# Two-pass raw-engine kernel: gated tanh state-space layer and Fourier-weight layer with two layer norms, with a chunked fixed-point scan between the passes

A Trainium2 kernel in raw Bass, reviewed for correctness before it was run.

## The reference

~~~python
import numpy as np
import jax
import jax.numpy as jnp
def _softmax(x, axis=-1):
    return jax.nn.softmax(x, axis=axis)
def _gelu(x):
    return jax.nn.gelu(x, approximate=True)
def _silu(x):
    return jax.nn.silu(x)
def _sigmoid(x):
    return jax.nn.sigmoid(x)
def _layernorm(x, axis=-1, eps=1e-05):
    m = jnp.mean(x, axis=axis, keepdims=True)
    v = jnp.var(x, axis=axis, keepdims=True)
    return (x - m) / jnp.sqrt(v + eps)
def _scatter_add(tgt, idx, src, axis=0):
    return tgt.at[idx].add(src)
def _segment_sum(src, seg, n):
    return jax.ops.segment_sum(src, seg, n)
kernel_name = 'mk_seq_postln_d1_jaxref_r2_901146'
def setup_inputs(seed: int=0):
    np.random.seed(seed)
    _w = jnp.asarray
    def _L0_attn_setup():
        import jax, jax.numpy as jnp
        import numpy as np
        BATCH, SEQ, D_MODEL, D_STATE = (8, 2048, 512, 16)
        LN_EPS = 1e-05
        key = jax.random.key(seed)
        ks = jax.random.split(key, 8)
        lin = lambda k, i, o: jax.random.normal(k, (i, o), jnp.float32) * (1.0 / np.sqrt(i))
        return {'x': jax.random.normal(ks[0], (BATCH, SEQ, D_MODEL), jnp.float32), 'ln_gamma': jnp.ones((D_MODEL,), jnp.float32), 'ln_beta': jnp.zeros((D_MODEL,), jnp.float32), 'A': jax.random.normal(ks[1], (D_STATE, D_STATE), jnp.float32) * 0.01, 'C': jax.random.normal(ks[2], (D_STATE, D_MODEL), jnp.float32) * 0.01, 'w_delta': lin(ks[3], D_MODEL, D_STATE), 'b_delta': jnp.zeros((D_STATE,), jnp.float32), 'w_in': lin(ks[4], D_MODEL, D_STATE), 'b_in': jnp.zeros((D_STATE,), jnp.float32), 'w_gate': lin(ks[5], D_MODEL, D_MODEL), 'b_gate': jnp.zeros((D_MODEL,), jnp.float32)}
    _L0_attn_in = _L0_attn_setup()
    def _L0_ffn_setup():
        import jax, jax.numpy as jnp
        import numpy as np
        B, N, D = (4, 1024, 512)
        SPARSITY = 0.01
        key = jax.random.key(seed)
        k1, k2, k3 = jax.random.split(key, 3)
        x = jax.random.normal(k1, (B, N, D), dtype=jnp.float32)
        spatial = jax.random.normal(k2, (D, D), dtype=jnp.float32) * 0.02
        freq = jnp.fft.fft(spatial, axis=-1)
        k = int(D * SPARSITY)
        mag = jnp.abs(freq)
        kth = jax.lax.top_k(mag, k)[0][:, -1:]
        w_sparse = jnp.where(mag >= kth, freq, 0.0 + 0j)
        bias = jax.random.normal(k3, (D,), dtype=jnp.float32) * 0.01
        return {'x': x, 'w_freq_real': jnp.real(w_sparse).astype(jnp.float32), 'w_freq_imag': jnp.imag(w_sparse).astype(jnp.float32), 'bias': bias}
    _L0_ffn_in = _L0_ffn_setup()
    _d = {'L0_attn_x': _L0_attn_in['x'], 'L0_attn_ln_gamma': _L0_attn_in['ln_gamma'], 'L0_attn_ln_beta': _L0_attn_in['ln_beta'], 'L0_attn_A': _L0_attn_in['A'], 'L0_attn_C': _L0_attn_in['C'], 'L0_attn_w_delta': _L0_attn_in['w_delta'], 'L0_attn_b_delta': _L0_attn_in['b_delta'], 'L0_attn_w_in': _L0_attn_in['w_in'], 'L0_attn_b_in': _L0_attn_in['b_in'], 'L0_attn_w_gate': _L0_attn_in['w_gate'], 'L0_attn_b_gate': _L0_attn_in['b_gate'], 'L0_ffn_w_freq_real': _L0_ffn_in['w_freq_real'], 'L0_ffn_w_freq_imag': _L0_ffn_in['w_freq_imag'], 'L0_ffn_bias': _L0_ffn_in['bias']}
    _x0 = _d['L0_attn_x']
    _d['L0_attn_x'] = jax.random.normal(jax.random.fold_in(jax.random.key(seed), 1), (8, 2048, 512), dtype=_x0.dtype)
    del _x0
    return _d
def reference(L0_attn_x, L0_attn_ln_gamma, L0_attn_ln_beta, L0_attn_A, L0_attn_C, L0_attn_w_delta, L0_attn_b_delta, L0_attn_w_in, L0_attn_b_in, L0_attn_w_gate, L0_attn_b_gate, L0_ffn_w_freq_real, L0_ffn_w_freq_imag, L0_ffn_bias):
    def _L0_attn_ref(x, ln_gamma, ln_beta, A, C, w_delta, b_delta, w_in, b_in, w_gate, b_gate):
        import jax, jax.numpy as jnp
        import numpy as np
        BATCH, SEQ, D_MODEL, D_STATE = (8, 2048, 512, 16)
        LN_EPS = 1e-05
        mu = jnp.mean(x, axis=-1, keepdims=True)
        var = jnp.var(x, axis=-1, keepdims=True)
        xn = (x - mu) / jnp.sqrt(var + LN_EPS) * ln_gamma + ln_beta
        delta = jax.nn.sigmoid(jnp.einsum('btd,ds->bts', xn, w_delta) + b_delta)
        B_t = jnp.einsum('btd,ds->bts', xn, w_in) + b_in
        gate = jax.nn.sigmoid(jnp.einsum('btd,de->bte', xn, w_gate) + b_gate)
        def step(h, inp):
            d_t, b_t = inp
            h_new = jnp.tanh(h * d_t @ A + b_t)
            return (h_new, h_new)
        h0 = jnp.zeros((x.shape[0], A.shape[0]), x.dtype)
        _, hs = jax.lax.scan(step, h0, (jnp.swapaxes(delta, 0, 1), jnp.swapaxes(B_t, 0, 1)))
        y = jnp.swapaxes(jnp.einsum('tbs,se->tbe', hs, C), 0, 1) * gate
        return y + x
    def _L0_ffn_ref(x, w_freq_real, w_freq_imag, bias):
        import jax, jax.numpy as jnp
        import numpy as np
        B, N, D = (4, 1024, 512)
        SPARSITY = 0.01
        w = jax.lax.complex(w_freq_real, w_freq_imag)
        x_freq = jnp.fft.fft(x, axis=-1)
        y_freq = jnp.einsum('bnd,do->bno', x_freq, w)
        y = jnp.real(jnp.fft.ifft(y_freq, axis=-1))
        return y + bias
    x = L0_attn_x
    x = _layernorm(x + _L0_attn_ref(x, L0_attn_ln_gamma, L0_attn_ln_beta, L0_attn_A, L0_attn_C, L0_attn_w_delta, L0_attn_b_delta, L0_attn_w_in, L0_attn_b_in, L0_attn_w_gate, L0_attn_b_gate), axis=-1)
    x = _layernorm(x + _L0_ffn_ref(x, L0_ffn_w_freq_real, L0_ffn_w_freq_imag, L0_ffn_bias), axis=-1)
    return x
_drawn_inputs = setup_inputs
def setup_inputs(seed=0):
    import zlib
    import numpy as np
    out = dict(_drawn_inputs(seed))
    spreads = {'L0_attn_ln_gamma': (1.0, 0.6),
     'L0_attn_ln_beta': (0.0, 0.8),
     'L0_attn_b_delta': (0.0, 2.0),
     'L0_attn_b_in': (0.0, 2.0),
     'L0_attn_b_gate': (0.0, 2.0)}
    factors = {'L0_attn_A': 64.0,
     'L0_attn_C': 7.912,
     'L0_attn_w_delta': 64.0,
     'L0_attn_w_in': 7.979,
     'L0_attn_w_gate': 8.0,
     'L0_ffn_bias': 8.0}
    for name, (base, spread) in spreads.items():
        noise = np.random.default_rng([zlib.crc32(name.encode()), seed]).standard_normal(out[name].shape)
        drawn = base * np.exp(spread * noise) if base else spread * noise
        out[name] = jnp.asarray(drawn.astype(out[name].dtype))
    for name, factor in factors.items():
        out[name] = (out[name] * factor).astype(out[name].dtype)
    return out
~~~

## The kernel

A first version; none has passed the check yet.

The kernel walks the 16384 rows twice in tiles of 128. The first pass normalises, projects to gate, delta and input, and spills the gate to DRAM. The Fourier layer is folded into one real 512x512 matrix, and the recurrence runs as 16-step chunks in parallel, for two rounds and, if the chunk ends still change, for 128. The second pass applies states and gate, both layer norms and the folded matrix. Wide products use fp16 high/low splits with power-of-two scales, and every cross-engine dependency is an explicit semaphore count.

~~~python
from contextlib import ExitStack
import numpy as np
import concourse.bass as bass
from concourse import mybir
P = 128
BATCH, SEQ, D = 8, 2048, 512
STATE = 16
KT = D // P
GROUPS = 4
GROUP_ROWS = BATCH * SEQ // GROUPS
QUADS = GROUP_ROWS // P
TILES = QUADS * GROUPS
OCTETS = TILES // 8
HALF = D // 2 + 1
CHUNK = 16
LANES = GROUP_ROWS // CHUNK
BATCH_LANES = SEQ // CHUNK
LN_EPS = 1e-5
SPLIT_TOP = 2.0 ** 14
ROW_SCALE = 2.0 ** 11
STATE_SCALE = 2.0 ** 14
ALU = mybir.AluOpType
ACT = mybir.ActivationFunctionType
F32 = mybir.dt.float32
F16 = mybir.dt.float16
I32 = mybir.dt.int32
AX = mybir.AxisListType
ABSMAX = bass.bass_isa.ReduceOp.absmax
C_IDENT, C_SELECT, C_MASK, C_LOROW, C_WIDTH = 0, P, 2 * P, 2 * P + GROUPS, 2 * P + GROUPS + 1
def exists(n):
    return not isinstance(n, int) or 0 <= n < TILES
def before(n, k):
    return not isinstance(n, int) or n >= k
def run_slots(engine, first, last, slot):
    for n in range(first, 8):
        slot(n, n % 8, n // 8)
    with engine.Fori(1, OCTETS - 1) as v:
        for k in range(8):
            slot(v * 8 + k, k, v)
    for n in range(TILES - 8, last + 1):
        slot(n, n % 8, n // 8)
def build(nc, x, gamma, beta, A, C, w_delta, b_delta, w_in, b_in, w_gate, b_gate, w_re, w_im,
          ffn_bias, consts, dft, out, gate_dram):
    ctx = ExitStack()
    with ctx:
        def sb(name, shape, dt=F32):
            return ctx.enter_context(nc.sbuf_tensor(name, shape, dt))
        def sem(name):
            return ctx.enter_context(nc.semaphore(name))
        x_sb = sb("x_sb", [P, 2, GROUPS, D])
        gate_sb = sb("gate_sb", [P, 2, GROUPS, D])
        out_sb = sb("out_sb", [P, 2, GROUPS, D])
        norm_sb = sb("norm_sb", [P, 4, D])
        hi_sb = sb("hi_sb", [P, 2, KT, P], F16)
        lo_sb = sb("lo_sb", [P, 2, KT, P], F16)
        gsum_sb = sb("gsum_sb", [P, 2, D])
        wg_raw = sb("wg_raw", [P, KT, D])
        wg_fold = sb("wg_fold", [P, KT, D])
        m_sb, w_sb, zb_sb = wg_fold, wg_fold, wg_raw
        wg_hi = sb("wg_hi", [P, KT, D], F16)
        wg_lo = sb("wg_lo", [P, KT, D], F16)
        wp_raw = sb("wp_raw", [P, KT, 2, STATE])
        wp_rep = sb("wp_rep", [P, KT, GROUPS, 2 * STATE])
        wp_fold = sb("wp_fold", [P, KT, 2 * STATE])
        wp_hi = sb("wp_hi", [P, KT, 2 * STATE], F16)
        wp_lo = sb("wp_lo", [P, KT, 2 * STATE], F16)
        gamma_sb = sb("gamma_sb", [P, KT])
        beta_sb = sb("beta_sb", [P, KT])
        beta_rep = sb("beta_rep", [P, KT, P])
        bias_row = sb("bias_row", [1, 2, D])
        ones_sb = sb("ones_sb", [P, P])
        gbias_sb = sb("gbias_sb", [P, D])
        fbias_sb = sb("fbias_sb", [P, D])
        zb_in = sb("zb_in", [P, 1])
        zbias = sb("zbias", [P, 1])
        cst = sb("cst", [P, C_WIDTH])
        ident = cst[:, C_IDENT:C_IDENT + P]
        select = cst[:, C_SELECT:C_SELECT + P]
        scan_a = sb("scan_a", [P, P])
        c_rep = sb("c_rep", [P, D])
        c_hi = sb("c_hi", [P, D], F16)
        c_lo = sb("c_lo", [P, D], F16)
        cg_hi = sb("cg_hi", [P, GROUPS, D], F16)
        cg_lo = sb("cg_lo", [P, GROUPS, D], F16)
        amax = sb("amax", [P, 4])
        amax_all = sb("amax_all", [P, 4])
        amax_pos = sb("amax_pos", [P, 4])
        pow2 = sb("pow2", [P, 4])
        pow2_inv = sb("pow2_inv", [P, 4])
        scale = sb("scale", [P, 4])
        unscale = sb("unscale", [P, 4])
        zrow = sb("zrow", [P, P])
        z_sb = sb("z_sb", [P, GROUP_ROWS])
        del_sb = sb("del_sb", [P, GROUP_ROWS])
        h_sb = sb("h_sb", [P, GROUP_ROWS])
        h16 = sb("h16", [P, GROUP_ROWS], F16)
        hd = sb("hd", [P, LANES])
        hd_first = sb("hd_first", [P, LANES])
        ends = sb("ends", [P, LANES])
        differ = sb("differ", [P, LANES])
        n_differ = sb("n_differ", [P, 1])
        flag = sb("flag", [1, 1], I32)
        w_re_sb = sb("w_re_sb", [P, KT, D])
        w_im_sb = sb("w_im_sb", [P, KT, D])
        cos_sb = sb("cos_sb", [P, KT, HALF])
        sin_sb = sb("sin_sb", [P, KT, HALF])
        even_sb = sb("even_sb", [P, 2, 2, HALF])
        pt_sb = out_sb[:, 0]
        qt_sb = out_sb[:, 1]
        m_split = w_re_sb[:].bitcast(F16)
        m_hi, m_lo = m_split[:, :, 0:D], m_split[:, :, D:2 * D]
        bn = sb("bn", [P, 4, 6])
        mv = sb("mv", [P, 4, 2])
        veps = sb("veps", [P, 4])
        rstd = sb("rstd", [P, 4])
        c_eps = sb("c_eps", [P, 1])
        c_eps4 = sb("c_eps4", [P, 1])
        c_half = sb("c_half", [P, 1])
        wsum = sb("wsum", [P, 4])
        negmu = sb("negmu", [P, 4])
        vsum = sb("vsum", [P, 4])
        var2 = sb("var2", [P, 4])
        rnorm2 = sb("rnorm2", [P, 4])
        rstd2 = sb("rstd2", [P, 4])
        c_mean = sb("c_mean", [P, 1])
        c_epsd = sb("c_epsd", [P, 1])
        c_rootd = sb("c_rootd", [P, 1])
        nbias2 = sb("nbias2", [P, 4])
        bank = [ctx.enter_context(nc.psum_tensor(f"bank{i}", [P, 512], F32)) for i in range(8)]
        ps_t, ps_g, ps_z, ps_x, ps_y = bank[0:2], bank[2:4], bank[4:6], bank[6], bank[4:6]
        def tiles_of(t):
            return t.rearrange("(g u p) d -> u p g d", g=GROUPS, p=P)
        x_v, out_v, gate_v = tiles_of(x), tiles_of(out), tiles_of(gate_dram)
        s_wa = sem("weights_loaded")
        s_wb = sem("fourier_loaded")
        s_pool_const = sem("pool_constants")
        s_dve = sem("dve_step")
        s_amax = sem("amax_ready")
        s_amax_all = sem("amax_reduced")
        s_brep = sem("beta_replicated")
        s_bias_mm = sem("bias_products")
        s_wready = sem("weights_split")
        s_xl = [sem(f"x_loaded{i}") for i in range(2)]
        s_gst = [sem(f"gate_stored{i}") for i in range(2)]
        s_bn = sem("a_bn")
        s_aggr = sem("a_variance")
        s_veps = sem("a_variance_eps")
        s_rstd = sem("a_rstd")
        s_norm = sem("a_norm")
        s_t = sem("a_transposed")
        s_hi = sem("a_hi")
        s_lo = sem("a_lo")
        s_gate = sem("a_gate_products")
        s_proj = sem("a_projections")
        s_gsum = sem("a_gate_logits")
        s_gsig = sem("a_gate")
        s_zrow = sem("a_zrow")
        s_zt = sem("a_z_transposed")
        s_del = sem("a_delta")
        s_z = sem("a_z")
        s_e_mm = sem("m_products")
        s_even = sem("m_even_copied")
        s_pq = sem("m_pq")
        s_u_mm = sem("m_products2")
        s_u = sem("m_u_copied")
        s_m = sem("m_ready")
        s_msplit = sem("m_split")
        s_hd = sem("scan_hd")
        s_pre = sem("scan_pre")
        s_h = sem("scan_h")
        s_cmp = sem("scan_compared")
        s_cnt = sem("scan_counted")
        s_flag = sem("scan_flag")
        s_dscan = sem("scan_dve")
        s_h16 = sem("h16_ready")
        s_bx = [sem(f"b_x_loaded{i}") for i in range(2)]
        s_bg = [sem(f"b_gate_loaded{i}") for i in range(2)]
        s_bst = [sem(f"b_stored{i}") for i in range(2)]
        s_y = sem("b_y")
        s_gy = sem("b_gated")
        s_v = sem("b_v")
        s_bbn = sem("b_bn")
        s_baggr = sem("b_variance")
        s_bveps = sem("b_variance_eps")
        s_brstd = sem("b_rstd")
        s_bnorm = sem("b_norm")
        s_bt = sem("b_transposed")
        s_bhi = sem("b_hi")
        s_blo = sem("b_lo")
        s_f = sem("b_ffn_products")
        s_zb = sem("b_residual")
        s_w = sem("b_w")
        s_negmu = sem("b_negmu")
        s_sq = sem("b_squares")
        s_var2 = sem("b_var2")
        s_rnorm2 = sem("b_rnorm2")
        s_rstd2 = sem("b_rstd2")
        s_nb2 = sem("b_nbias2")
        s_out = sem("b_out")
        block = ctx.enter_context(nc.Block())
        N_WA = [0]
        @block.sync
        def _(sp):
            def load_x(u, par, loaded):
                sp.dma_start(x_sb[:, par], x_v[u]).then_inc(loaded[par], 16)
            def first_pass(u, par, v):
                if not isinstance(u, int) or u + 2 < QUADS:
                    sp.wait_ge(s_norm, (u + 1) * 4)
                    load_x(u + 2, par, s_xl)
                sp.wait_ge(s_gsig, (u + 1) * 4)
                sp.dma_start(gate_v[u], gate_sb[:, par]).then_inc(s_gst[par], 16)
            load_x(0, 0, s_xl)
            load_x(1, 1, s_xl)
            with sp.Fori(0, OCTETS - 1) as v:
                first_pass(v * 2, 0, v)
                first_pass(v * 2 + 1, 1, v)
            first_pass(QUADS - 2, 0, OCTETS - 1)
            first_pass(QUADS - 1, 1, OCTETS - 1)
            def load_b(u, par):
                load_x(u, par, s_bx)
                sp.dma_start(gate_sb[:, par], gate_v[u]).then_inc(s_bg[par], 16)
            def second_pass(u, par):
                if not isinstance(u, int) or u + 2 < QUADS:
                    sp.wait_ge(s_bnorm, (u + 1) * 4)
                    load_b(u + 2, par)
                sp.wait_ge(s_out, (u + 1) * 4)
                sp.dma_start(out_v[u], out_sb[:, par]).then_inc(s_bst[par], 16)
            sp.wait_ge(s_norm, TILES)
            sp.wait_ge(s_gst[0], 16 * OCTETS)
            sp.wait_ge(s_gst[1], 16 * OCTETS)
            load_b(0, 0)
            load_b(1, 1)
            with sp.Fori(0, OCTETS - 1) as v:
                second_pass(v * 2, 0)
                second_pass(v * 2 + 1, 1)
            second_pass(QUADS - 2, 0)
            second_pass(QUADS - 1, 1)
            sp.wait_ge(s_bst[0], 16 * OCTETS)
            sp.wait_ge(s_bst[1], 16 * OCTETS)
        WA_LOADS = [
            (wg_raw[:], w_gate.rearrange("(t p) n -> p t n", p=P)),
            (wp_raw[:, :, 0, :], w_delta.rearrange("(t p) n -> p t n", p=P)),
            (wp_raw[:, :, 1, :], w_in.rearrange("(t p) n -> p t n", p=P)),
            (gamma_sb[:], gamma),
            (beta_sb[:], beta),
            (bias_row[0:1, 0, :], b_gate.rearrange("(a n) -> a n", a=1)),
            (bias_row[0:1, 1, :], ffn_bias.rearrange("(a n) -> a n", a=1)),
            (cst[:], consts),
        ]
        for g in range(GROUPS):
            p0, p1 = g * 2 * STATE, g * 2 * STATE + STATE
            WA_LOADS += [
                (zb_in[p0:p0 + STATE, :], b_delta.rearrange("(n a) -> n a", a=1)),
                (zb_in[p1:p1 + STATE, :], b_in.rearrange("(n a) -> n a", a=1)),
                (c_rep[p0:p0 + STATE, :], C),
                (c_rep[p1:p1 + STATE, :], C),
            ]
        SCAN_A_LOADS = [(scan_a[g * 32:g * 32 + STATE, g * 32 + r * STATE:g * 32 + (r + 1) * STATE], A)
                        for g in range(GROUPS) for r in range(2)]
        WB_LOADS = [
            (w_re_sb[:], w_re.rearrange("(t p) n -> p t n", p=P)),
            (w_im_sb[:], w_im.rearrange("(t p) n -> p t n", p=P)),
            (cos_sb[:], dft[0].rearrange("(t p) n -> p t n", p=P)),
            (sin_sb[:], dft[1].rearrange("(t p) n -> p t n", p=P)),
        ]
        @block.scalar
        def _(act):
            for dst, src in WA_LOADS:
                act.dma_start(dst, src).then_inc(s_wa, 16)
            act.wait_ge(s_pool_const, 1)
            for dst, src in SCAN_A_LOADS + WB_LOADS:
                act.dma_start(dst, src).then_inc(s_wb, 16)
            def hi(n, k):
                act.wait_ge(s_t, n + 1)
                if before(n, 2):
                    act.wait_ge(s_proj, n - 1)
                nc.scalar.activation(hi_sb[:, k % 2], ps_t[k % 2][:], ACT.Copy,
                                     scale=ROW_SCALE).then_inc(s_hi, 1)
            def sigmoid_gate(n, k, v):
                act.wait_ge(s_gsum, n + 1)
                if k % 4 == 0 and before(n, 8):
                    act.wait_ge(s_gst[k // 4], v * 16)
                nc.scalar.activation(gate_sb[:, k // 4, k % 4], gsum_sb[:, k % 2],
                                     ACT.Sigmoid).then_inc(s_gsig, 1)
            def delta(u):
                act.wait_ge(s_zt, u + 1)
                nc.scalar.activation(del_sb[:, bass.ts(u, P)], ps_x[:, 0:P], ACT.Sigmoid,
                                     bias=zbias[:], scale=unscale[:, 1:2]).then_inc(s_del, 1)
            act.wait_ge(s_wready, 1)
            def slot(n, k, v):
                if exists(n + 1):
                    hi(n + 1, k + 1)
                if exists(n - 2):
                    sigmoid_gate(n - 2, (k - 2) % 8, v if k >= 2 else v - 1)
                if k % 4 == 2 and exists(n - 4):
                    delta(v * 2 + k // 4 - 1)
            run_slots(act, -1, TILES + 2, slot)
            for i in range(KT):
                act.wait_ge(s_e_mm, i + 1)
                if i >= 2:
                    act.wait_ge(s_pq, i - 1)
                b = bank[4 * (i % 2):4 * (i % 2) + 4]
                nc.scalar.activation(even_sb[:, i % 2, 0], b[0][:, 0:HALF], ACT.Copy)
                nc.scalar.activation(even_sb[:, i % 2, 1], b[2][:, 0:HALF], ACT.Copy).then_inc(s_even, 1)
            for i in range(KT):
                act.wait_ge(s_u_mm, i + 1)
                act.wait_ge(s_pq, KT)
                if i >= 2:
                    act.wait_ge(s_m, i - 1)
                nc.scalar.activation(even_sb[:, i % 2, 0], bank[2 * (i % 2)][:, 0:HALF], ACT.Copy,
                                     scale=1.0 / D).then_inc(s_u, 1)
            def scan_round(r):
                for s in range(CHUNK):
                    act.wait_ge(s_pre, r * CHUNK + s + 1)
                    nc.scalar.activation(h_sb[:, s::CHUNK], bank[s % 2][:, 0:LANES],
                                         ACT.Tanh).then_inc(s_h, 1)
            scan_round(0)
            scan_round(1)
            act.wait_ge(s_flag, 1)
            changed = act.value_load(flag[0:1, 0:1])
            with act.If(changed > 0):
                with act.Fori(2, BATCH_LANES) as r:
                    scan_round(r)
            def b_hi(n, k):
                act.wait_ge(s_bt, n + 1)
                if before(n, 2):
                    act.wait_ge(s_f, n - 1)
                nc.scalar.activation(hi_sb[:, k % 2], ps_t[k % 2][:], ACT.Copy,
                                     scale=ROW_SCALE).then_inc(s_bhi, 1)
            def squares(n, k):
                act.wait_ge(s_negmu, n + 1)
                nc.scalar.activation(gsum_sb[:, 0], w_sb[:, k % 4], ACT.Square, bias=negmu[:, k % 4:k % 4 + 1],
                                     accum_out=vsum[:, k % 4:k % 4 + 1]).then_inc(s_sq, 1)
            def result(n, k, v):
                act.wait_ge(s_nb2, n + 1)
                if k % 4 == 0 and before(n, 8):
                    act.wait_ge(s_bst[k // 4], v * 16)
                nc.scalar.activation(out_sb[:, k // 4, k % 4], w_sb[:, k % 4], ACT.Identity,
                                     bias=nbias2[:, k % 4:k % 4 + 1],
                                     scale=rstd2[:, k % 4:k % 4 + 1]).then_inc(s_out, 1)
            def slot(n, k, v):
                if exists(n + 1):
                    b_hi(n + 1, k + 1)
                if exists(n - 1):
                    squares(n - 1, (k - 1) % 8)
                if exists(n - 2):
                    result(n - 2, (k - 2) % 8, v if k >= 2 else v - 1)
            run_slots(act, -1, TILES + 1, slot)
        @block.gpsimd
        def _(pool):
            pool.memset(scan_a[:], 0.0).then_inc(s_pool_const, 1)
            pool.memset(c_eps[:], LN_EPS)
            pool.memset(c_eps4[:], LN_EPS / 4)
            pool.memset(c_mean[:], -1.0 / D)
            pool.memset(c_epsd[:], LN_EPS * D)
            pool.memset(c_rootd[:], float(np.sqrt(D)))
            pool.memset(c_half[:], -0.5).then_inc(s_pool_const, 1)
            pool.wait_ge(s_pool_const, 2)
            pool.wait_ge(s_amax, 1)
            pool.partition_all_reduce(amax_all[:, 0:3], amax[:, 0:3], P, ABSMAX).then_inc(s_amax_all, 1)
            def rstd_of(n, k, var_ready, veps_ready, rstd_ready, eps):
                c = slice(k % 4, k % 4 + 1)
                pool.wait_ge(var_ready, n + 1)
                pool.tensor_tensor(veps[:, c], mv[:, k % 4, 1:2], eps[:], ALU.add).then_inc(veps_ready, 1)
                pool.wait_ge(veps_ready, n + 1)
                pool.tensor_tensor(rstd[:, c], veps[:, c], c_half[:], ALU.pow).then_inc(rstd_ready, 1)
            def slot(n, k, v):
                if exists(n + 3):
                    rstd_of(n + 3, (k + 3) % 8, s_aggr, s_veps, s_rstd, c_eps)
            run_slots(pool, -3, TILES - 4, slot)
            pool.wait_ge(s_amax, 2)
            pool.partition_all_reduce(amax_all[:, 3:4], amax[:, 3:4], P, ABSMAX).then_inc(s_amax_all, 1)
            def residual(n, k, v):
                pool.wait_ge(s_gy, n + 1)
                if k % 4 == 0:
                    pool.wait_ge(s_bx[k // 4], v * 16 + 16)
                pool.tensor_tensor(x_sb[:, k // 4, k % 4], x_sb[:, k // 4, k % 4],
                                   gate_sb[:, k // 4, k % 4], ALU.add).then_inc(s_v, 1)
            def add_bias(n, k):
                pool.wait_ge(s_bnorm, n + 1)
                if before(n, 4):
                    pool.wait_ge(s_w, n - 3)
                pool.tensor_tensor(zb_sb[:, k % 4], norm_sb[:, k % 4], fbias_sb[:],
                                   ALU.add).then_inc(s_zb, 1)
            def minus_mean(n, k):
                c = slice(k % 4, k % 4 + 1)
                pool.wait_ge(s_w, n + 1)
                pool.tensor_tensor(negmu[:, c], wsum[:, c], c_mean[:], ALU.mult).then_inc(s_negmu, 1)
            def scale_and_bias(n, k):
                c = slice(k % 4, k % 4 + 1)
                pool.wait_ge(s_sq, n + 1)
                pool.tensor_tensor(var2[:, c], vsum[:, c], c_epsd[:], ALU.add).then_inc(s_var2, 1)
                pool.wait_ge(s_var2, n + 1)
                pool.tensor_tensor(rnorm2[:, c], var2[:, c], c_half[:], ALU.pow).then_inc(s_rnorm2, 1)
                pool.wait_ge(s_rnorm2, n + 1)
                pool.tensor_tensor(rstd2[:, c], rnorm2[:, c], c_rootd[:], ALU.mult).then_inc(s_rstd2, 1)
                pool.wait_ge(s_rstd2, n + 1)
                pool.tensor_tensor(nbias2[:, c], negmu[:, c], rstd2[:, c], ALU.mult).then_inc(s_nb2, 1)
            def slot(n, k, v):
                if exists(n - 1):
                    minus_mean(n - 1, (k - 1) % 8)
                if exists(n + 3):
                    rstd_of(n + 3, (k + 3) % 8, s_baggr, s_bveps, s_brstd, c_eps4)
                if exists(n + 2):
                    add_bias(n + 2, (k + 2) % 8)
                if exists(n - 1):
                    scale_and_bias(n - 1, (k - 1) % 8)
                if exists(n + 4):
                    residual(n + 4, (k + 4) % 8, v if k < 4 else v + 1)
            run_slots(pool, -4, TILES, slot)
        @block.vector
        def _(dve):
            steps = [0]
            def wait_own(instruction):
                steps[0] += 1
                instruction.then_inc(s_dve, 1)
                dve.wait_ge(s_dve, steps[0])
            nc.vector.memset(ones_sb[:], 1.0)
            nc.vector.memset(hd_first[:], 0.0)
            dve.wait_ge(s_wa, 16 * len(WA_LOADS))
            for t in range(KT):
                nc.vector.tensor_copy(wp_rep[:, t].rearrange("p g s -> p g s"),
                                      wp_raw[:, t:t + 1].rearrange("p t a s -> p t (a s)")
                                      .to_broadcast([P, GROUPS, 2 * STATE]))
            for t in range(KT):
                last = nc.vector.tensor_scalar(beta_rep[:, t], ident, 0.0, beta_sb[:, t:t + 1],
                                               ALU.mult, ALU.add)
            last.then_inc(s_brep, 1)
            for t in range(KT):
                nc.vector.tensor_scalar(wg_fold[:, t], wg_raw[:, t], gamma_sb[:, t:t + 1], None, ALU.mult)
                last = nc.vector.tensor_scalar(wp_fold[:, t], wp_raw[:, t].rearrange("p a s -> p (a s)"),
                                               gamma_sb[:, t:t + 1], None, ALU.mult)
            wait_own(last)
            nc.vector.tensor_reduce(amax[:, 0:1], wg_fold[:].rearrange("p t n -> p (t n)"), AX.X,
                                    ALU.max, apply_absolute_value=True)
            nc.vector.tensor_reduce(amax[:, 1:2], wp_fold[:].rearrange("p t n -> p (t n)"), AX.X,
                                    ALU.max, apply_absolute_value=True)
            nc.vector.tensor_reduce(amax[:, 2:3], c_rep[:], AX.X, ALU.max,
                                    apply_absolute_value=True).then_inc(s_amax, 1)
            def scales(a, b):
                wait_own(nc.vector.tensor_scalar(amax_pos[:, a:b], amax_all[:, a:b], 1e-30, None, ALU.max))
                wait_own(nc.vector.tensor_scalar(pow2[:, a:b].bitcast(I32), amax_pos[:, a:b].bitcast(I32),
                                                 0x7F800000, None, ALU.bitwise_and))
                wait_own(nc.vector.reciprocal(pow2_inv[:, a:b], pow2[:, a:b]))
                wait_own(nc.vector.tensor_scalar(unscale[:, a:b], pow2[:, a:b],
                                                 1.0 / (SPLIT_TOP * ROW_SCALE), None, ALU.mult))
                if a == 0:
                    nc.vector.tensor_scalar(unscale[:, 2:3], pow2[:, 2:3],
                                            0.5 / (SPLIT_TOP * STATE_SCALE), None, ALU.mult)
                wait_own(nc.vector.tensor_scalar(scale[:, a:b], pow2_inv[:, a:b], SPLIT_TOP, None, ALU.mult))
            def split(high, low, src, m):
                wait_own(nc.vector.tensor_scalar(high, src, scale[:, m:m + 1], None, ALU.mult))
                wait_own(nc.vector.scalar_tensor_tensor(low, src, scale[:, m:m + 1], high, ALU.mult,
                                                        ALU.subtract))
            dve.wait_ge(s_amax_all, 1)
            scales(0, 3)
            split(wg_hi[:], wg_lo[:], wg_fold[:], 0)
            split(wp_hi[:], wp_lo[:], wp_fold[:], 1)
            split(c_hi[:], c_lo[:], c_rep[:], 2)
            for g in range(GROUPS):
                mask = cst[:, C_MASK + g:C_MASK + g + 1]
                nc.vector.tensor_scalar(cg_hi[:, g], c_hi[:], mask, None, ALU.mult)
                nc.vector.tensor_scalar(cg_lo[:, g], c_lo[:], mask, None, ALU.mult)
            dve.wait_ge(s_bias_mm, 1)
            nc.vector.tensor_tensor(zbias[:], bank[2][:, 0:1], zb_in[:], ALU.add)
            nc.vector.tensor_copy(gbias_sb[:], bank[0][:])
            wait_own(nc.vector.tensor_copy(fbias_sb[:], bank[1][:]))
            nc.vector.sem_inc(s_wready, 1)
            def aggregate(n, k, aggr_done):
                nc.vector.bn_aggr(mv[:, k % 4], bn[:, k % 4]).then_inc(aggr_done, 1)
            def a_statistics(n, k, v):
                if k % 4 == 0:
                    dve.wait_ge(s_xl[k // 4], v * 16 + 16)
                nc.vector.bn_stats(bn[:, k % 4], x_sb[:, k // 4, k % 4]).then_inc(s_bn, 1)
            def a_normalise(n, k):
                dve.wait_ge(s_rstd, n + 1)
                if before(n, 4):
                    dve.wait_ge(s_t, n - 3)
                nc.vector.tensor_scalar(norm_sb[:, k % 4], x_sb[:, k // 4, k % 4], mv[:, k % 4, 0:1],
                                        rstd[:, k % 4:k % 4 + 1], ALU.subtract,
                                        ALU.mult).then_inc(s_norm, 1)
            def low_half(n, k, hi_done, lo_done):
                dve.wait_ge(hi_done, n + 1)
                nc.vector.scalar_tensor_tensor(lo_sb[:, k % 2].rearrange("p t r -> p (t r)"), ps_t[k % 2][:],
                                               ROW_SCALE, hi_sb[:, k % 2].rearrange("p t r -> p (t r)"),
                                               ALU.mult, ALU.subtract).then_inc(lo_done, 1)
            def gate_logits(n, k):
                dve.wait_ge(s_gate, n + 1)
                if before(n, 2):
                    dve.wait_ge(s_gsig, n - 1)
                nc.vector.scalar_tensor_tensor(gsum_sb[:, k % 2], ps_g[k % 2][:], unscale[:, 0:1],
                                               gbias_sb[:], ALU.mult, ALU.add).then_inc(s_gsum, 1)
            def copy_zrow(u, q, v):
                dve.wait_ge(s_proj, (u + 1) * 4)
                if before(u, 1):
                    dve.wait_ge(s_zt, u)
                nc.vector.tensor_copy(zrow[:], ps_z[q % 2][:, 0:P]).then_inc(s_zrow, 1)
            def copy_z(u):
                dve.wait_ge(s_del, u + 1)
                nc.vector.tensor_scalar(z_sb[:, bass.ts(u, P)], ps_x[:, 0:P], unscale[:, 1:2], zbias[:],
                                        ALU.mult, ALU.add).then_inc(s_z, 1)
            def slot(n, k, v):
                if exists(n + 1):
                    low_half(n + 1, k + 1, s_hi, s_lo)
                if k % 4 == 0 and exists(n - 4):
                    copy_zrow(v * 2 + k // 4 - 1, k // 4 + 1, v)
                if k % 4 == 2 and exists(n - 4):
                    copy_z(v * 2 + k // 4 - 1)
                if exists(n - 1):
                    gate_logits(n - 1, (k - 1) % 8)
                if exists(n + 3):
                    a_statistics(n + 3, (k + 3) % 8, v if k < 5 else v + 1)
                if exists(n + 3):
                    dve.wait_ge(s_bn, n + 4)
                if exists(n + 2):
                    a_normalise(n + 2, (k + 2) % 8)
                if exists(n + 3):
                    aggregate(n + 3, (k + 3) % 8, s_aggr)
            run_slots(dve, -3, TILES + 2, slot)
            for i in range(KT):
                dve.wait_ge(s_even, i + 1)
                b = bank[4 * (i % 2):4 * (i % 2) + 4]
                even, odd, even2, odd2 = even_sb[:, i % 2, 0], b[1], even_sb[:, i % 2, 1], b[3]
                nc.vector.tensor_tensor(pt_sb[:, i, 0:HALF], even[:, 0:HALF], odd[:, 0:HALF], ALU.add)
                nc.vector.tensor_tensor(pt_sb[:, i, HALF:D], even[:, HALF - 2:0:-1],
                                        odd[:, HALF - 2:0:-1], ALU.subtract)
                nc.vector.tensor_tensor(qt_sb[:, i, 0:HALF], even2[:, 0:HALF], odd2[:, 0:HALF], ALU.subtract)
                nc.vector.tensor_tensor(qt_sb[:, i, HALF:D], even2[:, HALF - 2:0:-1],
                                        odd2[:, HALF - 2:0:-1], ALU.add).then_inc(s_pq, 1)
            for i in range(KT):
                dve.wait_ge(s_u, i + 1)
                even, odd = even_sb[:, i % 2, 0], bank[2 * (i % 2) + 1]
                nc.vector.scalar_tensor_tensor(m_sb[:, i, 0:HALF], odd[:, 0:HALF], -1.0 / D,
                                               even[:, 0:HALF], ALU.mult, ALU.add)
                nc.vector.scalar_tensor_tensor(m_sb[:, i, HALF:D], odd[:, HALF - 2:0:-1], 1.0 / D,
                                               even[:, HALF - 2:0:-1], ALU.mult, ALU.add).then_inc(s_m, 1)
            dve.wait_ge(s_m, KT)
            nc.vector.tensor_reduce(amax[:, 3:4], m_sb[:].rearrange("p t n -> p (t n)"), AX.X,
                                    ALU.max, apply_absolute_value=True).then_inc(s_amax, 1)
            dve.wait_ge(s_amax_all, 2)
            scales(3, 4)
            split(m_hi, m_lo, m_sb[:], 3)
            nc.vector.sem_inc(s_msplit, 1)
            dve.wait_ge(s_del, QUADS)
            last_step = h_sb[:, CHUNK - 1::CHUNK]
            def scan_round(r, k0):
                if not (isinstance(r, int) and r == 0):
                    dve.wait_ge(s_h, k0)
                    nc.vector.tensor_copy(ends[:], last_step)
                    for b in range(2):
                        a, z = b * BATCH_LANES, (b + 1) * BATCH_LANES
                        last = nc.vector.tensor_tensor(
                            hd_first[:, a + 1:z], h_sb[:, a * CHUNK + CHUNK - 1:(z - 1) * CHUNK:CHUNK],
                            del_sb[:, (a + 1) * CHUNK:z * CHUNK:CHUNK], ALU.mult)
                    last.then_inc(s_hd, 1)
                for s in range(1, CHUNK):
                    dve.wait_ge(s_h, k0 + s)
                    nc.vector.tensor_tensor(hd[:], h_sb[:, s - 1::CHUNK], del_sb[:, s::CHUNK],
                                            ALU.mult).then_inc(s_hd, 1)
                if not (isinstance(r, int) and r == 0):
                    dve.wait_ge(s_h, k0 + CHUNK)
            nc.vector.sem_inc(s_hd, 1)
            scan_round(0, 0)
            scan_round(1, CHUNK)
            nc.vector.tensor_tensor(differ[:], last_step, ends[:], ALU.not_equal).then_inc(s_dscan, 1)
            dve.wait_ge(s_dscan, 1)
            nc.vector.tensor_reduce(n_differ[:], differ[:], AX.X, ALU.add).then_inc(s_cmp, 1)
            dve.wait_ge(s_cnt, 1)
            nc.vector.tensor_copy(flag[:], bank[2][0:1, 0:1]).then_inc(s_flag, 1)
            dve.wait_ge(s_flag, 1)
            changed = dve.value_load(flag[0:1, 0:1])
            with dve.If(changed > 0):
                with dve.Fori(2, BATCH_LANES) as r:
                    scan_round(r, r * CHUNK)
            nc.vector.tensor_scalar(h16[:], h_sb[:], cst[:, C_LOROW:C_LOROW + 1], None,
                                    ALU.mult).then_inc(s_dscan, 1)
            dve.wait_ge(s_dscan, 2)
            nc.vector.scalar_tensor_tensor(h16[:], h_sb[:], STATE_SCALE, h16[:], ALU.mult,
                                           ALU.add).then_inc(s_h16, 1)
            def gated(n, k, v):
                dve.wait_ge(s_y, n + 1)
                if k % 4 == 0:
                    dve.wait_ge(s_bg[k // 4], v * 16 + 16)
                nc.vector.scalar_tensor_tensor(gate_sb[:, k // 4, k % 4], ps_y[k % 2][:], unscale[:, 2:3],
                                               gate_sb[:, k // 4, k % 4], ALU.mult,
                                               ALU.mult).then_inc(s_gy, 1)
            def b_statistics(n, k):
                dve.wait_ge(s_v, n + 1)
                nc.vector.bn_stats(bn[:, k % 4], x_sb[:, k // 4, k % 4]).then_inc(s_bbn, 1)
            def b_normalise(n, k):
                dve.wait_ge(s_brstd, n + 1)
                if before(n, 4):
                    dve.wait_ge(s_bt, n - 3)
                    dve.wait_ge(s_zb, n - 3)
                nc.vector.tensor_scalar(norm_sb[:, k % 4], x_sb[:, k // 4, k % 4], mv[:, k % 4, 0:1],
                                        rstd[:, k % 4:k % 4 + 1], ALU.subtract,
                                        ALU.mult).then_inc(s_bnorm, 1)
            def ffn_sum(n, k):
                dve.wait_ge(s_f, n + 1)
                dve.wait_ge(s_zb, n + 1)
                if before(n, 4):
                    dve.wait_ge(s_out, n - 3)
                nc.vector.scalar_tensor_tensor(w_sb[:, k % 4], ps_g[k % 2][:], unscale[:, 3:4],
                                               zb_sb[:, k % 4], ALU.mult, ALU.add,
                                               accum_out=wsum[:, k % 4:k % 4 + 1]).then_inc(s_w, 1)
            def slot(n, k, v):
                if exists(n + 1):
                    low_half(n + 1, k + 1, s_bhi, s_blo)
                if exists(n - 1):
                    ffn_sum(n - 1, (k - 1) % 8)
                if exists(n + 2):
                    b_normalise(n + 2, (k + 2) % 8)
                if exists(n + 3):
                    b_statistics(n + 3, (k + 3) % 8)
                    dve.wait_ge(s_bbn, n + 4)
                if exists(n + 4):
                    gated(n + 4, (k + 4) % 8, v if k < 4 else v + 1)
                if exists(n + 3):
                    aggregate(n + 3, (k + 3) % 8, s_baggr)
            run_slots(dve, -4, TILES, slot)
        @block.tensor
        def _(pe):
            pe.wait_ge(s_brep, 1)
            for t in range(KT):
                nc.tensor.matmul(bank[0][:], beta_rep[:, t], wg_raw[:, t], start=(t == 0), stop=False)
                nc.tensor.matmul(bank[2][:, 0:1], wp_rep[:, t].rearrange("p g s -> p (g s)"),
                                 beta_sb[:, t:t + 1], start=(t == 0), stop=(t == KT - 1))
            nc.tensor.matmul(bank[0][:], ones_sb[0:1, :], bias_row[0:1, 0, :], start=False, stop=True)
            nc.tensor.matmul(bank[1][:], ones_sb[0:1, :], bias_row[0:1, 1, :], start=True,
                             stop=True).then_inc(s_bias_mm, 1)
            pe.wait_ge(s_wready, 1)
            def transpose(n, k, norm_done, hi_done, lo_done, t_done):
                pe.wait_ge(norm_done, n + 1)
                if before(n, 2):
                    pe.wait_ge(hi_done, n - 1)
                    pe.wait_ge(lo_done, n - 1)
                for t in range(KT):
                    last = nc.tensor.transpose(ps_t[k % 2][:, t * P:(t + 1) * P],
                                               norm_sb[:, k % 4, t * P:(t + 1) * P], ident)
                last.then_inc(t_done, 1)
            def product(dst, k, w_hi, w_lo):
                for t in range(KT):
                    nc.tensor.matmul(dst, hi_sb[:, k % 2, t], w_hi[:, t], start=(t == 0), stop=False)
                    nc.tensor.matmul(dst, hi_sb[:, k % 2, t], w_lo[:, t], start=False, stop=False)
                for t in range(KT):
                    last = nc.tensor.matmul(dst, lo_sb[:, k % 2, t], w_hi[:, t], start=False,
                                            stop=(t == KT - 1))
                return last
            def products(n, k, v):
                pe.wait_ge(s_hi, n + 1)
                pe.wait_ge(s_lo, n + 1)
                if before(n, 2):
                    pe.wait_ge(s_gsum, n - 1)
                product(ps_g[k % 2][:], k, wg_hi, wg_lo).then_inc(s_gate, 1)
                if k % 4 == 0 and before(n, 8):
                    pe.wait_ge(s_zrow, v * 2 + k // 4 - 1)
                g = k % 4
                product(ps_z[k // 4][:, g * 32:(g + 1) * 32], k, wp_hi, wp_lo).then_inc(s_proj, 1)
            def z_transpose(u):
                pe.wait_ge(s_zrow, u + 1)
                if before(u, 1):
                    pe.wait_ge(s_del, u)
                    pe.wait_ge(s_z, u)
                nc.tensor.transpose(ps_x[:, 0:P], zrow[:], ident).then_inc(s_zt, 1)
            def slot(n, k, v):
                if exists(n + 1):
                    transpose(n + 1, k + 1, s_norm, s_hi, s_lo, s_t)
                if k % 4 == 1 and exists(n - 4):
                    z_transpose(v * 2 + k // 4 - 1)
                if exists(n):
                    products(n, k, v)
            run_slots(pe, -1, TILES + 1, slot)
            pe.wait_ge(s_wb, 16 * len(SCAN_A_LOADS + WB_LOADS))
            pe.wait_ge(s_gsum, TILES)
            pe.wait_ge(s_lo, TILES)
            pe.wait_ge(s_zrow, QUADS)
            pe.wait_ge(s_del, QUADS)
            pe.wait_ge(s_z, QUADS)
            for i in range(KT):
                if i >= 2:
                    pe.wait_ge(s_pq, i - 1)
                b = bank[4 * (i % 2):4 * (i % 2) + 4]
                for dst, w, f in ((b[0], w_re_sb, cos_sb), (b[1], w_im_sb, sin_sb),
                                  (b[2], w_im_sb, cos_sb), (b[3], w_re_sb, sin_sb)):
                    for t in range(KT):
                        last = nc.tensor.matmul(dst[:, 0:HALF], w[:, t, i * P:(i + 1) * P], f[:, t],
                                                start=(t == 0), stop=(t == KT - 1))
                last.then_inc(s_e_mm, 1)
            pe.wait_ge(s_pq, KT)
            for i in range(KT):
                if i >= 2:
                    pe.wait_ge(s_m, i - 1)
                b = bank[2 * (i % 2):2 * (i % 2) + 2]
                for dst, w, f in ((b[0], pt_sb, cos_sb), (b[1], qt_sb, sin_sb)):
                    for t in range(KT):
                        last = nc.tensor.matmul(dst[:, 0:HALF], w[:, t, i * P:(i + 1) * P], f[:, t],
                                                start=(t == 0), stop=(t == KT - 1))
                last.then_inc(s_u_mm, 1)
            pe.wait_ge(s_m, KT)
            def scan_round(r, k0):
                def inputs(s):
                    nc.tensor.matmul(bank[s % 2][:, 0:LANES], select, z_sb[:, s::CHUNK],
                                     start=True, stop=False)
                if not (isinstance(r, int) and r == 0):
                    pe.wait_ge(s_h, k0)
                inputs(0)
                for s in range(CHUNK):
                    pe.wait_ge(s_hd, k0 + s + 1)
                    nc.tensor.matmul(bank[s % 2][:, 0:LANES], scan_a[:], (hd if s else hd_first)[:],
                                     start=False, stop=True).then_inc(s_pre, 1)
                    if s + 1 < CHUNK:
                        inputs(s + 1)
            scan_round(0, 0)
            scan_round(1, CHUNK)
            pe.wait_ge(s_cmp, 1)
            nc.tensor.matmul(bank[2][0:1, 0:1], n_differ[:], ones_sb[:, 0:1], start=True,
                             stop=True).then_inc(s_cnt, 1)
            pe.wait_ge(s_flag, 1)
            changed = pe.value_load(flag[0:1, 0:1])
            with pe.If(changed > 0):
                with pe.Fori(2, BATCH_LANES) as r:
                    scan_round(r, r * CHUNK)
            pe.wait_ge(s_h16, 1)
            pe.wait_ge(s_msplit, 1)
            def states_out(n, k, v):
                if before(n, 2):
                    pe.wait_ge(s_gy, n - 1)
                u = v * 2 + k // 4
                g = k % 4
                nc.tensor.matmul(ps_y[k % 2][:], h16[:, bass.ts(u, P)], cg_hi[:, g], start=True, stop=False)
                nc.tensor.matmul(ps_y[k % 2][:], h16[:, bass.ts(u, P)], cg_lo[:, g], start=False,
                                 stop=True).then_inc(s_y, 1)
            def ffn(n, k):
                pe.wait_ge(s_bhi, n + 1)
                pe.wait_ge(s_blo, n + 1)
                if before(n, 2):
                    pe.wait_ge(s_w, n - 1)
                product(ps_g[k % 2][:], k, m_hi, m_lo).then_inc(s_f, 1)
            def slot(n, k, v):
                if exists(n + 1):
                    transpose(n + 1, k + 1, s_bnorm, s_bhi, s_blo, s_bt)
                if exists(n + 4):
                    states_out(n + 4, (k + 4) % 8, v if k < 4 else v + 1)
                if exists(n):
                    ffn(n, k)
            run_slots(pe, -4, TILES - 1, slot)
_INS = ["L0_attn_x", "L0_attn_ln_gamma", "L0_attn_ln_beta", "L0_attn_A", "L0_attn_C", "L0_attn_w_delta",
        "L0_attn_b_delta", "L0_attn_w_in", "L0_attn_b_in", "L0_attn_w_gate", "L0_attn_b_gate",
        "L0_ffn_w_freq_real", "L0_ffn_w_freq_imag", "L0_ffn_bias"]
def shape_constants():
    c = np.zeros((P, C_WIDTH), np.float32)
    c[:, C_IDENT:C_IDENT + P] = np.eye(P)
    for g in range(GROUPS):
        for s in range(STATE):
            k = g * 32 + STATE + s
            c[k, C_SELECT + g * 32 + s] = c[k, C_SELECT + g * 32 + STATE + s] = 1.0
            c[k, C_LOROW] = -STATE_SCALE
        c[g * 32:(g + 1) * 32, C_MASK + g] = 1.0
    return c
def fourier_constants():
    jk = np.outer(np.arange(D), np.arange(HALF)) % D
    a = 2.0 * np.pi * jk / D
    return np.stack([np.cos(a), np.sin(a)]).astype(np.float32)
def kernel(**inputs):
    import concourse.bacc as _bacc
    from concourse.bass_utils import run_bass_kernel_spmd as _run
    nc = _bacc.Bacc("TRN2", target_bir_lowering=False, num_devices=1)
    arrays = {name: np.ascontiguousarray(inputs[name]) for name in _INS}
    arrays["L0_attn_x"] = arrays["L0_attn_x"].reshape(BATCH * SEQ, D)
    for name in ("L0_attn_ln_gamma", "L0_attn_ln_beta"):
        arrays[name] = np.ascontiguousarray(arrays[name].reshape(KT, P).T)
    arrays["shape_constants"] = shape_constants()
    arrays["fourier_constants"] = fourier_constants()
    args = [nc.dram_tensor(k, a.shape, mybir.dt.from_np(a.dtype), kind="ExternalInput").ap()
            for k, a in arrays.items()]
    out = nc.dram_tensor("out", (BATCH * SEQ, D), F32, kind="ExternalOutput").ap()
    gate_dram = nc.dram_tensor("gate_dram", (BATCH * SEQ, D), F32, kind="Internal").ap()
    build(nc, *args, out, gate_dram)
    r = _run(nc, [arrays], core_ids=[0])
    return r.results[0]["out"].reshape(BATCH, SEQ, D)
~~~

## The check

The check is the build for the chip, then a run in the instruction-level simulator with its race detector on. The run must end, and the outputs must be finite and agree with the reference within bounds. The ways it can end:

A. it passes
B. a data race: two accesses to the same memory (SBUF, PSUM or DRAM) that nothing orders, a PSUM bank conflict among them
C. a semaphore race: a wait that different increments can meet, or an increment or clear that is not ordered with a wait and can change what the wait sees
D. deadlock or hang: instructions wait on each other for ever, whether the build finds the cycle, the simulator stops, or the run times out
E. NaN or inf turns up in an output or on the way
F. wrong values: finite, but they differ from the reference by more than the check allows
G. a read of memory that was never written or still holds another tile's data, or an access out of bounds
H. the build refuses the kernel: no space, an operand or instruction that the hardware rules do not allow, or a check of the builder such as low-precision accumulation
I. the chip stops the program with an error

## The review, before the run

**Slot pipelines.** `run_slots` unrolls tiles up to 7, loops `v` = 1..14, then unrolls from tile 120. `before` is always true inside the loop, so its smallest indices matter. The gate-store wait is reached only at k' = 0 or 4, first at n' = 8 and 12, where `v * 16` = 16 is the store of two quads earlier. `copy_zrow` gives odd `u` bank 5 and even `u` bank 4, matching `ps_z[k // 4]`. The tails reach tile 127 or quad 31 on every engine.

**PSUM.**
- `ps_t`: the DVE read follows ACT through `hi_done`. PE rewrites after `s_hi` and `s_lo` reach n-1. Safe.
- `ps_g`, `ps_y` and `ps_x` are guarded by `s_gsum`/`s_w`, `s_gy` and `s_del` + `s_z`. Safe.
- `ps_z` takes four sequential groups in one bank. Each start clears bits, not data (the Trainium skill, PSUM page), and no group is resumed. Safe.
- The Fourier stage waits for all readers of banks 0 to 6. ACT and DVE then read different banks.

**SBUF reuse.**
- `norm_sb` waits on `s_t`, or on `s_bt` and `s_zb`, at n-3.
- `w_sb` waits on `s_out` n-3, which also frees `wsum`, `negmu` and `vsum`.
- `zb_sb` waits on `s_w` n-3.
- `hi_sb` waits on `s_proj`/`s_f`; `lo_sb` inherits that through `s_hi`/`s_bhi`.
- Aliases: `m_sb` is split before `w_sb` is written. `m_hi` overwrites `w_re_sb` only after the PE products. `pt_sb` is dead before `result`.
- `load_b` waits for every gate store before reading `gate_dram`.

**Same-engine reads after writes.** The preamble uses `wait_own`. `bn_aggr` follows `dve.wait_ge(s_bn, n + 4)`, and `h16` waits on `s_dscan`. Pool's `nbias2` reads `negmu` after `s_sq`, which ACT raises only after `s_negmu`.

**Scan counts.** `sem_inc(s_hd, 1)` plus 15 gives 16 in round 0; round 1 adds 1 + 15. PE waits for k0+s+1, so the counts match. `inputs(s + 1)` overwrites the bank ACT read at step s-1; the preceding `s_hd` wait implies that tanh ended. `hd_first` slices have 127 elements on both sides, and columns 0 and 128 stay zero. Equal chunk ends mean a fixed point. Otherwise rounds 2..127 complete 128 rounds, enough for 128 lanes per batch.

**Deadlock.** In pass B, DVE slot 4u+4 needs quad u+2. Its load is issued after `s_bnorm` of quad u and `s_out` of quad u-1, both from earlier slots. No cycle found.

**DMA semaphores.** Each parity has its own semaphore with one transfer in flight. `s_wa` (24 loads, 384) and `s_wb` (12 loads, 192) are awaited only in full.

**Numerics.** Scaled weights stay below 2^15. Normalised rows are at most √512·2048 ≈ 46341, below the fp16 limit. The factor 0.5 with `LN_EPS / 4` reproduces the norm of 2x + y·gate. The mirrored halves have 255 columns with correct signs, and M = (P·Cos − Q·Sin)/D. Low-row states cancel the high rounding.

**Space.** SBUF totals about 209.4 kB per partition, against roughly 213 kB usable (the Trainium skill, SBUF page). It is tight but fits. PSUM uses exactly eight banks, and about 71 semaphores are taken.

**Least trust: operand forms at build time.** `activation(hi_sb[:, k % 2], ps_t[k % 2][:], ...)` pairs a [128,4,128] output with a [128,512] input, while `low_half` flattens its operands. The negative slices `HALF - 2:0:-1`, `accum_out` on `scalar_tensor_tensor` and Pool `ALU.pow` also depend on the builder. Element counts agree everywhere. DVE operations take at most one PSUM input, and Pool takes none.

Chances: A 56%, B 6%, C 2%, D 4%, E 3%, F 9%, G 2%, H 16%, I 2%.

Forecast: A

## The result

The version passed the check.

## Why

The pass fits an ordering that can be followed in the code. These are the places where a small slip would have mattered.

**Load counts with an offset.** `a_statistics(n + 3, (k + 3) % 8, v if k < 5 else v + 1)` reaches a quad start at k = 5. The tile is 8v+8, whose data is load number v+2 on parity 0. The wait `v * 16 + 16` with v+1 passed in gives 16(v+2), which is exact. Passing plain `v` would let the wait be met by the previous load, and `bn_stats` would race the DMA. `gated` uses the same form with its change at k = 4.

**Gate buffer against its store.** `act.wait_ge(s_gst[k // 4], v * 16)` is the wait that keeps a sigmoid off a half of `gate_sb` still being read by the DMA. Each parity has one store in flight, so the count cannot be filled by a different transfer. `gate_dram` is read back only after both parities reach `16 * OCTETS`.

**Scan hand-off.** At step s, PE waits for `s_hd` k0+s+1. DVE raises that only after `s_h` reaches k0+s, so the tanh of step s-1 has ended. Only then does `inputs(s + 1)` overwrite that tanh's bank. Issuing `inputs(s + 1)` before the wait would race with ACT.

Round 0 has no `hd_first` product, and `nc.vector.sem_inc(s_hd, 1)` supplies the missing count. Without it, DVE would stop at its first `dve.wait_ge(s_h, k0 + s)`. PE would stop at `pe.wait_ge(s_hd, k0 + s + 1)` with s = 0. DVE needs ACT's first tanh, which needs PE's first `s_pre`, so the three would hang.

**Bare increments.** The three `nc.vector.sem_inc` calls are not attached to a producing instruction. `s_wready` and `s_msplit` each follow a `wait_own`. The one on `s_hd` releases `hd_first`, whose memset stands before every `wait_own` of the preamble. Dropping the `wait_own` on the last bias copy would let `s_wready` announce unfinished data.

**Aliases.** `m_hi` and `m_lo` overlay `w_re_sb`. The split follows `s_m`, which follows `s_pq` and thus every first-stage product. `w_sb` overlays `m_sb` but is first written after the split, which ends in a `wait_own` on the same engine.

**Numbers.** Scaled weights stay below 2^15, and normalised rows times `ROW_SCALE` are bounded by about 46341. A `ROW_SCALE` of 2^12 would allow 92682, above the fp16 limit, for an extreme row. The 0.5 in `unscale[:, 2:3]` pairs with `LN_EPS / 4`; changing only one would alter the epsilon or the sum.

**Doubled waits.** Not every guard is needed. In `hi`, `act.wait_ge(s_proj, n - 1)` is already implied: the wait covers the products of tile n-2, PE issues the transpose of tile n, which `s_t` announces, one slot later, and its matmuls finish in order. So the pass does not prove each wait line individually.

**Not settled.** The result does not show whether `changed > 0` held, so the looped scan rounds may or may not have executed. It shows no error margin either. No variant with a wait removed was run, so the slips above are read from the code, not run.

## On a chip

The Trainium skill's VectorE page describes a trn2 bug in which high-rate semaphore increments from one engine can deadlock another; this kernel increments densely from several engines, and no chip run is shown. Whether the tanh, sigmoid and Pool `ALU.pow` results stay as close to the reference on silicon is also open, since nothing shown gives the margin.

## The review in hindsight

The forecast was right. The deciding steps were concrete counts: "the counts match" was earned by adding 1 + 15 per round against k0+s+1, and "the preceding `s_hd` wait implies that tanh ended" closed the most exposed bank reuse. Adding up SBUF to about 209.4 kB against roughly 213 kB removed the space question.

One omission is real. Under "Same-engine reads after writes" the review says of the preamble only that it "uses `wait_own`". It never looks at what makes the three bare `nc.vector.sem_inc` calls safe, though `s_wready` and `s_msplit` release other engines. The closing lines were there: each of these two follows a `wait_own`, and the `hd_first` memset behind the `s_hd` release stands long before it.

The review also lists waits as the guards of their buffers without noting that some, such as `s_proj` in `hi`, are already implied by PE order. That did no harm to the forecast. The operand forms it trusted least were accepted by this build; the code alone could not have closed that point.

## What to carry to other kernels

In a software-pipelined kernel with hand-written semaphores, compute each wait at the unrolled slot where the offset index wraps, since the trip number passed there decides whether the wait covers the new transfer or the previous one. For every bare `sem_inc`, which is not attached to any compute instruction, find a wait on that engine, standing between the data and the increment, that cannot be met before the producer of the data has completed, or, where the data is that engine's own compute, an explicit drain there. Where one round of a loop skips a producer, check that its count is supplied some other way. A pass shows that the set of waits suffices for the check on the paths that ran, not that each one is needed.
